# A change to a kernel

A Trainium2 kernel in Tile for eight cores. Each change is traced through the code before it is run; then its result is given, and at the end why.

## The inputs

From the reference program:

~~~python
kernel_name = 'mk_seq_postln_d2_jaxref_r4_3b41f1'
~~~

The reference program's inputs, by name, type and shape, before any split over the cores:

~~~text
L0_attn_hidden_states: bfloat16 [1, 4096, 256]
L0_attn_Wq: bfloat16 [256, 256]
L0_attn_bq: bfloat16 [256]
L0_attn_Wk: bfloat16 [256, 256]
L0_attn_bk: bfloat16 [256]
L0_attn_Wv: bfloat16 [256, 256]
L0_attn_bv: bfloat16 [256]
L0_ffn_Wg: bfloat16 [256, 8]
L0_ffn_Wu: bfloat16 [8, 256, 512]
L0_ffn_Wd: bfloat16 [8, 512, 256]
L0_ffn_W1: bfloat16 [256, 512]
L0_ffn_W2: bfloat16 [512, 256]
L1_attn_Wk: bfloat16 [256, 256]
L1_attn_Wv: bfloat16 [256, 256]
L1_attn_Wr: bfloat16 [256, 256]
L1_attn_Wo: bfloat16 [256, 256]
L1_attn_time_decay: bfloat16 [256]
L1_attn_time_first: bfloat16 [256]
L1_attn_mixer_scale: bfloat16 [256]
L1_attn_Wfc: bfloat16 [1024, 256]
L1_attn_Wmlp: bfloat16 [256, 1024]
L1_attn_mlp_scale: bfloat16 [256]
L1_ffn_Wg: bfloat16 [256, 8]
L1_ffn_bg: bfloat16 [8]
L1_ffn_W1: bfloat16 [8, 256, 1024]
L1_ffn_W2: bfloat16 [8, 256, 1024]
L1_ffn_W3: bfloat16 [8, 1024, 256]
~~~

## The kernel

This version passes the check below. Parts that the changes do not touch are left out, as marked.

~~~python
from contextlib import ExitStack
import concourse.bass as bass
from concourse import mybir
from concourse.kernels.custom_comms import mesh
from concourse.libnrt import TRN2_NUM_CORES_PER_NODE, PhysicalAddress, logical_to_physical_core_id
from concourse.replica_groups import get_dma_mask_from_physical
F32 = mybir.dt.float32
F16 = mybir.dt.float16
BF = mybir.dt.bfloat16
I32 = mybir.dt.int32
U32 = mybir.dt.uint32
A = mybir.ActivationFunctionType
X = mybir.AxisListType.X
OP = mybir.AluOpType
GROUPS = [list(range(8))]
CAP = 640
NEG = -30000.0
RSC = 1.0 / 64.0
def input_shard_spec():
    ax = ("core_a", "core_b", "hbm")
    return {
        "L1_ffn_W1": (ax, None, None),
        "L1_ffn_W2": (ax, None, None),
        "L1_ffn_W3": (ax, None, None),
    }
def kernel(tc, ins, outs):
    nc = tc.nc
    V, S, G, T = nc.vector, nc.scalar, nc.gpsimd, nc.tensor
    out = outs[0]
    with ExitStack() as es:
        cst = es.enter_context(tc.sbuf_pool(name="cst", bufs=1))
        wts = es.enter_context(tc.sbuf_pool(name="wts", bufs=1))
        act = es.enter_context(tc.sbuf_pool(name="act", bufs=1))
        wk = es.enter_context(tc.sbuf_pool(name="wk", bufs=2))
        ps = es.enter_context(tc.psum_pool(name="ps", bufs=1))
        def pst(tag, bufs, dt=F32):
            return ps.tile([128, 512 if dt == F32 else 1024], dt, name="p" + tag, tag=tag, bufs=bufs)
        def bs(dt=F32):
            return pst("s", 3, dt)
        def be(dt=F32):
            return pst("e", 3, dt)
        def sm(dt=F32):
            return pst("m", 2, dt)
        pid = nc.partition_id()
        esA = ExitStack()
        actA = esA.enter_context(tc.sbuf_pool(name="actA", bufs=1))
        sp_order = es.enter_context(ExitStack())
        sp_order.enter_context(tc.manual_schedule(engines={mybir.EngineType.SP}))
        hs = ins["L0_attn_hidden_states"]
        xn = act.tile([128, 6, 256], BF, name="xn")
        nc.sync.dma_start(out=xn[:, 0:4, :], in_=hs[0, bass.ds(pid * 512, 512), :].rearrange("(t p) c -> p t c", p=128))
        nc.scalar.dma_start(out=xn[0:64, 4, :], in_=hs[0, 0:64, :])
        nc.scalar.dma_start(out=xn[64:128, 4, :], in_=hs[0, 4032:4096, :])
        nc.sync.dma_start(out=xn[0:64, 5, :], in_=hs[0, bass.ds((pid * 512 + 4032) % 4096, 64), :])
        nc.sync.dma_start(out=xn[64:128, 5, :], in_=hs[0, bass.ds((pid * 512 + 512) % 4096, 64), :])
        def load(name, shape, pat, eng, **kw):
            t = wts.tile(shape, BF, name="w_" + name)
            eng.dma_start(out=t[:], in_=ins[name][:].rearrange(pat, **kw))
            return t
        wkk = load("L0_attn_Wk", [128, 2, 256], "(m p) i -> p m i", nc.scalar, p=128)
        wq = load("L0_attn_Wq", [128, 2, 256], "(m p) i -> p m i", nc.scalar, p=128)
        wv = load("L0_attn_Wv", [128, 2, 256], "(m p) i -> p m i", nc.scalar, p=128)
        qcb = cst.tile([128, 4], BF, name="qcb")
        V.memset(qcb[:], 0.0)
        bqv = ins["L0_attn_bq"][:].rearrange("(g j d) -> j d g", j=4, d=16)
        for j in range(4):
            nc.sync.dma_start(out=qcb[32 * j : 32 * j + 16, :], in_=bqv[j])
        bvb = cst.tile([128, 256], BF, name="bvb")
        nc.scalar.dma_start(out=bvb[:], in_=ins["L0_attn_bv"][:].rearrange("(o c) -> o c", o=1).to_broadcast([128, 256]))
        wl = {}
        def later(*names):
            for n in names:
                name, shape, pat = LATE[n]
                wl[n] = load(name, shape, pat, nc.sync, p=128)
        LATE = {
            "wg0": ("L0_ffn_Wg", [128, 2, 8], "(k p) e -> p k e"),
            "w1": ("L0_ffn_W1", [128, 2, 512], "(k p) f -> p k f"),
            "w2": ("L0_ffn_W2", [128, 4, 256], "(k p) f -> p k f"),
            "l1wk": ("L1_attn_Wk", [128, 2, 256], "(m p) i -> p m i"),
            "l1wv": ("L1_attn_Wv", [128, 2, 256], "(m p) i -> p m i"),
            "l1wr": ("L1_attn_Wr", [128, 2, 256], "(m p) i -> p m i"),
            "l1wo": ("L1_attn_Wo", [128, 2, 256], "(m p) i -> p m i"),
            "wfc": ("L1_attn_Wfc", [128, 8, 256], "(m p) i -> p m i"),
            "wmlp": ("L1_attn_Wmlp", [128, 2, 1024], "(m p) i -> p m i"),
# ... lines 85 to 89 left out
        wu = wts.tile([128, 8, 2, 512], BF, name="wu")
        wd = wts.tile([128, 8, 4, 256], BF, name="wd")
        def later_e(e0, e1):
            for e in range(e0, e1):
                nc.sync.dma_start(out=wu[:, e], in_=ins["L0_ffn_Wu"][e].rearrange("(k p) f -> p k f", p=128))
                nc.sync.dma_start(out=wd[:, e], in_=ins["L0_ffn_Wd"][e].rearrange("(k p) f -> p k f", p=128))
        vecs = wts.tile([128, 4, 2], BF, name="vecs")
# ... lines 97 to 99 left out
        idb = cst.tile([128, 128], BF, name="idb")
        idh = cst.tile([128, 128], F16, name="idh")
# ... lines 102 to 104 left out
        sel = cst.tile([128, 4, 4], F32, name="sel")
        G.memset(sel[:], 0.0)
        G.affine_select(out=sel[:], in_=sel[:], pattern=[[-1, 4], [-32, 4]], base=-16, channel_multiplier=1, compare_op=OP.not_equal, fill=1.0)
        ind = cst.tile([128, 4], F32, name="ind")
        V.tensor_reduce(out=ind[:], in_=sel[:], op=OP.add, axis=X)
        relt = cst.tile([128, 8, 8], F32, name="relt")
        G.iota(relt[:], pattern=[[1, 8], [-1, 8]], base=-1, channel_multiplier=0, allow_small_or_imprecise_dtypes=True)
        wqT = wts.tile([128, 2, 16, 32], BF, name="wqT")
        wkT = wts.tile([128, 2, 16, 32], BF, name="wkT")
        wvT = wts.tile([128, 2, 256], BF, name="wvT")
        G.memset(wkT[:], 0.0)
        G.memset(wqT[:], 0.0)
        Mq = actA.tile([128, 2, 16, 32], F16, name="Mq")
        Qz = actA.tile([128, 4, 4, 640], F16, name="Qz")
        for g in range(4):
            for j in range(4):
                (G if g == 2 else V).memset(Qz[:, g, j], 0.0)
        G.memset(Mq[:], 0.0)
        idf = cst.tile([128, 128], F32, name="idf")
        G.tensor_copy(idf[:], idb[:])
        va = actA.tile([128, 10, 16, 17], F16, name="va")
        G.memset(va[:, :, :, 16:17], 1.0)
        rel = cst.tile([128, 8], F32, name="rel")
        V.tensor_copy(rel[:], relt[:, bass.ds(pid, 1), :].rearrange("p o r -> p (o r)"))
        is0 = cst.tile([128, 1], F32, name="is0")
        V.tensor_scalar(out=is0[:], in0=rel[:, 0:1], scalar1=-1.0, scalar2=None, op0=OP.is_equal)
        is7 = cst.tile([128, 1], F32, name="is7")
        V.tensor_scalar(out=is7[:], in0=rel[:, 7:8], scalar1=-1.0, scalar2=None, op0=OP.is_equal)
        km = cst.tile([128, 4], F32, name="km")
        V.tensor_scalar(out=km[:, 0:1], in0=ind[:, 3:4], scalar1=NEG, scalar2=None, op0=OP.mult)
        V.tensor_scalar(out=km[:, 1:2], in0=ind[:, 2:3], scalar1=NEG, scalar2=None, op0=OP.mult)
        for i, f in ((2, is0), (3, is7)):
            V.tensor_scalar(out=km[:, i : i + 1], in0=ind[:, 1:2], scalar1=f[:, 0:1], scalar2=NEG, op0=OP.mult, op1=OP.mult)
            V.tensor_tensor(out=km[:, i : i + 1], in0=km[:, i : i + 1], in1=ind[:, 0:1], op=OP.add)
        mh = cst.tile([128, 8], F32, name="mh")
        V.memset(mh[:], -0.5)
        def rstd_of(dst, var, eps, eng=None):
            n = dst.shape[-1]
            t = wk.tile([128, 8], F32, name="rst_t", tag="rst_t", bufs=6)
            (G if eng is None else eng).tensor_scalar(out=t[:, 0:n], in0=var, scalar1=eps, scalar2=None, op0=OP.add)
            G.tensor_tensor(out=dst, in0=t[:, 0:n], in1=mh[:, 0:n], op=OP.pow)
        def layernorm(dst, src):
            st = wk.tile([128, 6], F32, name="ln_st", tag="ln_st", bufs=4)
            mv = wk.tile([128, 2], F32, name="ln_mv", tag="ln_mv", bufs=4)
            rs = wk.tile([128, 1], F32, name="ln_rs", tag="ln_rs", bufs=4)
            V.bn_stats(st[:], src)
            V.bn_aggr(mv[:], st[:])
            rstd_of(rs[:], mv[:, 1:2], 1e-5)
            V.tensor_scalar(out=dst, in0=src, scalar1=mv[:, 0:1], scalar2=rs[:, 0:1], op0=OP.subtract, op1=OP.mult)
        def wT(w, mt, kt, dst_of, dt=BF):
            for k in range(kt):
                for m0 in range(0, mt, 8):
                    n = min(8, mt - m0)
                    tpp = sm(dt)
                    for m in range(n):
                        T.transpose(tpp[:, m * 128 : (m + 1) * 128], w[:, m0 + m, k * 128 : (k + 1) * 128], (idb if dt == BF else idh)[:])
                    dst_of(k, m0 * 128, tpp[:, 0 : n * 128], n * 128)
        def wT2(w):
            tpp = sm(BF)
            for k in range(2):
                for m in range(2):
                    T.transpose(tpp[:, k * 256 + m * 128 : k * 256 + (m + 1) * 128], w[:, m, k * 128 : (k + 1) * 128], idb[:])
            return tpp[:, 0:512]
        xT = actA.tile([128, 2, 768], BF, name="xT")
# ... lines 169 to 173 left out
        for k in range(2):
            (V.tensor_copy if k else S.copy)(xT[:, k, 64:576].rearrange("p (t c) -> p t c", t=4), tv[:, k])
        tp = be(BF)
        for t in range(2):
# ... lines 178 to 186 left out
        qc = cst.tile([128, 4], F32, name="qc")
        G.tensor_copy(qc[:], qcb[:])
        qcm = cst.tile([128, 2, 4], F32, name="qcm")
        for hf in range(2):
            G.tensor_scalar(out=qcm[:, hf], in0=qc[:], scalar1=ind[:, 1:2], scalar2=ind[:, 2 + hf : 3 + hf], op0=OP.add, op1=OP.add)
        KT = actA.tile([128, 4, 768], F16, name="KT")
        KE = actA.tile([128, 4, 4, 2, 64], F16, name="KE")
        Q0 = actA.tile([128, 4, 640], F16, name="Q0")
        for g in range(4):
            wk_ = wkT[:].rearrange("p k h r -> p k (h r)")[:, :, g * 128 : (g + 1) * 128]
            wq_ = wqT[:].rearrange("p k h r -> p k (h r)")[:, :, g * 128 : (g + 1) * 128]
            b1, b2, b3 = bs(), bs(), be()
            for k in range(2):
                T.matmul(b1[:], lhsT=wk_[:, k], rhs=xT[:, k, 0:512], start=k == 0, stop=k == 1)
# ... lines 201 to 204 left out
            for k in range(2):
                T.matmul(b3[:], lhsT=wq_[:, k], rhs=xT[:, k, 64:576], start=k == 0, stop=k == 1)
            V.tensor_scalar(out=KT[:, g, 64:128], in0=b1[:, 64:128], scalar1=km[:, 2:3], scalar2=None, op0=OP.add)
            S.activation(out=KT[:, g, 128:512], in_=b1[:, 128:512], func=A.Identity, bias=ind[:, 0:1])
            V.tensor_scalar(out=KT[:, g, 0:64], in0=b1[:, 0:64], scalar1=ind[:, 0:1], scalar2=None, op0=OP.add)
            V.tensor_scalar(out=KT[:, g, 512:576], in0=b2[:, 0:64], scalar1=km[:, 3:4], scalar2=None, op0=OP.add)
            V.tensor_scalar(out=KT[:, g, 576:768], in0=b2[:, 64:256], scalar1=ind[:, 0:1], scalar2=None, op0=OP.add)
            V.tensor_scalar(out=Q0[:, g, 512:640], in0=b2[:, 256:384], scalar1=qc[:, g : g + 1], scalar2=None, op0=OP.add)
            for hf in range(2):
                S.activation(
                    out=Q0[:, g, 0:512].rearrange("p (t u c) -> p u t c", u=2, c=64)[:, hf],
                    in_=b3[:].rearrange("p (t u c) -> p u t c", u=2, c=64)[:, hf],
                    func=A.Identity,
                    bias=qcm[:, hf, g : g + 1],
                )
# ... lines 220 to 222 left out
        def finish_q(i, mx, gh, late=False):
            mq = Mq[:, i % 2, 8 * gh : 8 * gh + 8]
            V.tensor_scalar(out=mq[:, :, 16:17], in0=mx[:, 2 * gh : 2 * gh + 2].rearrange("p g (j o) -> p (g j) o", o=1), scalar1=-1.0, scalar2=None, op0=OP.mult)
            tq = bs(F16) if late else sm(F16)
            for g in range(2):
                T.transpose(tq[:, g * 128 : (g + 1) * 128], mq[:, 4 * g : 4 * g + 4, :].rearrange("p h r -> p (h r)"), idh[:])
            mt = wk.tile([128, 2, 128], F16, name="mt", tag="mt", bufs=3)
            (V.tensor_copy if late else S.copy)(mt[:].rearrange("p g c -> p (g c)"), tq[:, 0:256])
            for j in range(4):
                r = slice(32 * j + 16, 32 * j + 17)
                nc.sync.dma_start(out=Qz[r, 2 * gh : 2 * gh + 2, j, i * 128 : i * 128 + 128], in_=mt[r, :, :])
        def av(i, keys, vtiles):
            n = len(keys(0))
            o = sm()
            for g in range(4):
                e = wk.tile([128, 4, 512], F16, name="E", tag="E", bufs=2)
                for c, kk in enumerate(keys(g)):
                    b = be()
                    T.matmul(b[:], lhsT=kk, rhs=Qz[:, g, :, i * 128 : i * 128 + 128], start=True, stop=True)
                    S.activation(out=e[:, c], in_=b[:], func=A.Exp, scale=0.25)
                for j in range(4):
                    h = g * 4 + j
# ... lines 245 to 247 left out
        def new_max():
            return wk.tile([128, 4, 4], F32, name="mx", tag="mx", bufs=3)
        def vsrc(i, k):
            if i == 0:
                return xT[:, k, 640:768]
            if i < 5:
                return xT[:, k, 64 + (i - 1) * 128 : 64 + i * 128]
        def vproj(i2):
            b = sm()
            for u in range(2):
                if i2 * 2 + u == 9:
                    continue
                i, o = i2 * 2 + u, slice(u * 256, u * 256 + 256)
                if i < 5:
                    for k in range(2):
                        T.matmul(b[:, o], lhsT=vsrc(i, k), rhs=wvT[:, k, :], start=k == 0, stop=k == 1)
                else:
                    for hf in range(2):
                        c = (i - 5) * 128 + hf * 192
                        for k in range(2):
                            T.matmul(b[64 * hf : 64 * hf + 64, o], lhsT=xT[:, k, c : c + 64], rhs=wvT[:, k, :], start=k == 0, stop=k == 1, tile_position=(0, 64 * hf))
            n = 1 if i2 == 4 else 2
            S.copy(va[:, i2 * 2 : i2 * 2 + n, :, 0:16], b[:, 0 : n * 256].rearrange("p (u h d) -> p u h d", u=n, d=16))
        bgh = wts.tile([128, 8], BF, name="bgh")
        nc.sync.dma_start(out=bgh[:], in_=ins["L1_ffn_bg"][:].rearrange("(o c) -> o c", o=1).to_broadcast([128, 8]))
        xres = act.tile([128, 4, 256], F32, name="xres")
        for t in range(4):
            G.tensor_tensor(out=xres[:, t], in0=xn[:, t], in1=bvb[:], op=OP.add)
        v32 = wts.tile([128, 4, 2], F32, name="v32")
        V.tensor_copy(v32[:], vecs[:])
        kT_ = wts.tile([128, 2, 256], BF, name="kT_")
        vT_ = wts.tile([128, 2, 256], BF, name="vT_")
        rT_ = wts.tile([128, 2, 256], BF, name="rT_")
        oT_ = wts.tile([128, 2, 256], F16, name="oT_")
        fcT = wts.tile([128, 2, 1024], BF, name="fcT")
        mpT = wts.tile([128, 8, 256], F16, name="mpT")
        dgs = wts.tile([128, 2, 2, 128], BF, name="dgs")
        for i in range(2):
            for m in range(2):
                V.tensor_scalar(out=dgs[:, i, m], in0=idb[:], scalar1=v32[:, 2 + i, m : m + 1], scalar2=None, op0=OP.mult)
        def prepT(w, dst, k, n):
            def go():
                p = sm(BF)
                for m in range(n):
                    T.transpose(p[:, m * 128 : (m + 1) * 128], w[:, m, k * 128 : (k + 1) * 128], idb[:])
                S.copy(dst[:, k, :], p[:, 0 : n * 128])
            return go
        def prepT2(w, dst):
            def go():
                S.copy(dst[:].rearrange("p k c -> p (k c)"), wT2(w))
            return go
        def prepS(w, dst, k, i):
            def go():
                p = sm()
                for u in range(2):
                    for m in range(2):
                        T.matmul(p[:, u * 256 + m * 128 : u * 256 + m * 128 + 128], lhsT=w[:, m, (k + u) * 128 : (k + u + 1) * 128], rhs=dgs[:, i, m], start=True, stop=True)
                S.copy(dst[:, k : k + 2].rearrange("p u c -> p (u c)"), p[:])
            return go
# ... lines 307 to 310 left out
        for h in range(16):
            g, j = h // 4, h % 4
            b = bs()
            if h < 8:
                r = slice(32 * j, 32 * j + 32)
                T.matmul(b[:], lhsT=Q0[r, g, 512:640], rhs=KT[r, g, 64:576], start=True, stop=True, tile_position=(32 * j, 0))
            else:
                T.matmul(b[:], lhsT=Qz[:, g, j, 512:640], rhs=KT[:, g, 64:576], start=True, stop=True)
            V.tensor_reduce(out=mxf[:, g, j : j + 1], in_=b[:], op=OP.max, axis=X)
# ... lines 320 to 323 left out
            if h in (5, 9):
                for g in range(0, 2) if h == 5 else range(2, 4):
                    for hf in range(2):
                        S.activation(
                            out=KE[:, g, :, hf, :],
                            in_=KT[:, g, hf * 192 : hf * 192 + 512].rearrange("p (a c) -> p a c", c=128)[:, :, 0:64],
                            func=A.Identity,
                            bias=km[:, hf : hf + 1],
                        )
            if h % 8 == 7:
                finish_q(4, mxf, h // 8)
        def local_max(p, late=False):
            mx = new_max()
            for h in range(16):
                b = bs()
                g, j = h // 4, h % 4
                q = Qz[:, g, j, p * 128 : p * 128 + 128]
                T.matmul(b[:, 0:128], lhsT=q, rhs=KT[:, g, 640:768], start=True, stop=True)
                T.matmul(b[:, 128:256], lhsT=q, rhs=KT[:, g, 64 + p * 128 : 192 + p * 128], start=True, stop=True)
                T.matmul(b[:, 256:384], lhsT=q, rhs=KE[:, g, p].rearrange("q a c -> q (a c)"), start=True, stop=True)
                V.tensor_reduce(out=mx[:, g, j : j + 1], in_=b[:, 0:384], op=OP.max, axis=X)
                if preps and h % 4 == 3:
                    preps.pop(0)()
                if h % 8 == 7:
                    finish_q(p, mx, h // 8, late)
        local_max(1)
        later_e(4, 6)
        ee = wts.tile([128, 2], F32, name="ee")
        eu = wts.tile([128, 2], F32, name="eu")
        ew = wts.tile([128, 2], F32, name="ew")
        S.activation(out=ee[:], in_=v32[:, 0], func=A.Exp)
        V.tensor_scalar(out=ee[:], in0=ee[:], scalar1=-1.0, scalar2=None, op0=OP.mult)
        S.activation(out=eu[:], in_=v32[:, 1], func=A.Exp)
        S.activation(out=ew[:], in_=ee[:], func=A.Exp)
        it = wts.tile([128, 512], F32, name="it")
        G.iota(it[:], pattern=[[1, 512]], base=0, channel_multiplier=0, allow_small_or_imprecise_dtypes=True)
        dec = wts.tile([128, 2, 512], F32, name="dec")
        cwt = wts.tile([128, 2, 8], F32, name="cwt")
        relc = wts.tile([128, 8], F32, name="relc")
        relm = wts.tile([128, 8], F32, name="relm")
        V.tensor_scalar(out=relc[:], in0=rel[:], scalar1=0.0, scalar2=512.0, op0=OP.max, op1=OP.mult)
        V.tensor_scalar(out=relm[:], in0=rel[:], scalar1=0.0, scalar2=None, op0=OP.is_ge)
        for m in range(2):
            S.activation(out=dec[:, m], in_=it[:], func=A.Exp, scale=ee[:, m : m + 1])
            S.activation(out=cwt[:, m], in_=relc[:], func=A.Exp, scale=ee[:, m : m + 1])
            V.tensor_tensor(out=cwt[:, m], in0=cwt[:, m], in1=relm[:], op=OP.mult)
        of = av(4, lambda g: [KT[:, g, 64 + kt * 128 : 192 + kt * 128] for kt in range(4)], (1, 2, 3, 4))
        pk = actA.tile([128, 16, 18], F32, name="pk")
        V.tensor_copy(pk[:, :, 0:17], of)
        mxh = actA.tile([128, 4, 4], F16, name="mxh")
        V.tensor_scalar(out=mxh[:], in0=mxf[:], scalar1=-1.0, scalar2=None, op0=OP.mult)
        V.tensor_copy(pk[:, :, 17].rearrange("p (g j) -> p g j", j=4), mxh[:])
        pka = actA.tile([128, 8, 288], F32, name="pka")
        mesh.tile_mesh_allgather_device(tc, pka[:], pk[:].rearrange("p h d -> p (h d)"), "R P F -> S P R F", replica_groups=GROUPS)
        ctx = act.tile([128, 4, 256], F32, name="ctx", tag="ctx")
        def local_ctx(p):
            olv = av(p, lambda g: [KT[:, g, 640:768], KT[:, g, 64 + p * 128 : 192 + p * 128], KE[:, g, p].rearrange("q a c -> q (a c)")], (0, 1 + p, 5 + p))
            rc = wk.tile([128, 16, 1], F32, name="rc", tag="rc", bufs=2)
            V.reciprocal(rc[:], olv[:, :, 16:17])
            V.tensor_tensor(out=ctx[:, p].rearrange("p (h d) -> p h d", d=16), in0=olv[:, :, 0:16], in1=rc[:].to_broadcast([128, 16, 16]), op=OP.mult)
        x1 = act.tile([128, 4, 256], F32, name="x1")
        x1T32 = act.tile([128, 2, 512], F32, name="x1T32", tag="xT32")
        HALVES = ((1, 2), (0, 3))
        POS = {1: 0, 2: 1, 0: 2, 3: 3}
        x1T = [act.tile([128, 2, 256], F16, name=f"x1T{i}") for i in range(2)]
        def to_T(src, t, late):
            b = sm()
            for k in range(2):
                T.transpose(b[:, k * 128 : (k + 1) * 128], src[:, k * 128 : (k + 1) * 128], idf[:])
            bv_ = b[:, 0:256].rearrange("p (k c) -> p k c", k=2)
            (V.tensor_copy if late else S.copy)(x1T[POS[t] // 2][:, :, POS[t] % 2 * 128 : POS[t] % 2 * 128 + 128], bv_)
            V.tensor_copy(x1T32[:, :, t * 128 : (t + 1) * 128], bv_)
        def post(t, late=False):
            V.tensor_tensor(out=ctx[:, t], in0=ctx[:, t], in1=xres[:, t], op=OP.add)
            layernorm(x1[:, t], ctx[:, t])
            to_T(x1[:, t], t, late)
        local_max(2)
        later_e(6, 8)
        local_ctx(1)
        local_max(0)
        later("wg1")
        local_ctx(2)
        post(1)
        post(2)
        wg0, w1, w2 = (wl[n] for n in ("wg0", "w1", "w2"))
        wg32 = wts.tile([128, 2, 8], F32, name="wg32")
        V.tensor_copy(wg32[:], wg0[:])
        def top2_weights(dl, w1_, w2_, n):
            ed = wk.tile([128, 4, 1], F32, name="ed")
            S.activation(out=ed[:, 0:n], in_=dl, func=A.Tanh, scale=0.5)
            V.tensor_scalar(out=w1_, in0=ed[:, 0:n], scalar1=-0.5, scalar2=0.5, op0=OP.mult, op1=OP.add)
            V.tensor_scalar(out=w2_, in0=ed[:, 0:n], scalar1=0.5, scalar2=0.5, op0=OP.mult, op1=OP.add)
        cw = act.tile([128, 4, 8], F32, name="cw0")
        acc = act.tile([128, 4, 256], F32, name="acc")
        def gate0(half):
            b = sm()
            for u, t in enumerate(half):
                for k in range(2):
                    T.matmul(b[:, u * 8 : u * 8 + 8], lhsT=x1T32[:, k, t * 128 : (t + 1) * 128], rhs=wg32[:, k, :], start=k == 0, stop=k == 1)
            lg = wk.tile([128, 2, 8], F32, name="lg")
            mx8 = wk.tile([128, 2, 8], F32, name="mx8")
            m1 = wk.tile([128, 2, 8], F32, name="m1")
            m12 = wk.tile([128, 2, 8], F32, name="m12")
            dl = wk.tile([128, 2, 1], F32, name="dl")
            V.tensor_copy(lg[:], b[:, 0:16].rearrange("p (t e) -> p t e", e=8))
            for u in range(2):
                V.max(mx8[:, u], lg[:, u])
            V.tensor_tensor(out=dl[:], in0=mx8[:, :, 1:2], in1=mx8[:, :, 0:1], op=OP.subtract)
            V.tensor_tensor(out=m1[:], in0=lg[:], in1=mx8[:, :, 0:1].to_broadcast([128, 2, 8]), op=OP.is_ge)
            V.tensor_tensor(out=m12[:], in0=lg[:], in1=mx8[:, :, 1:2].to_broadcast([128, 2, 8]), op=OP.is_ge)
            V.tensor_tensor(out=m12[:], in0=m12[:], in1=m1[:], op=OP.subtract)
            return m1, m12, dl
        def weigh0(half, gate):
            m1, m12, dl = gate
            wa = wk.tile([128, 2, 1], F32, name="wa")
            wb = wk.tile([128, 2, 1], F32, name="wb")
            top2_weights(dl[:], wa[:], wb[:], 2)
            for u, t in enumerate(half):
                V.tensor_scalar(out=m1[:, u], in0=m1[:, u], scalar1=wa[:, u], scalar2=None, op0=OP.mult)
                V.scalar_tensor_tensor(out=cw[:, t], in0=m12[:, u], scalar=wb[:, u], in1=m1[:, u], op0=OP.mult, op1=OP.add)
        hTs = {}
        def up0(hi, e):
            up = w1[:] if e < 0 else wu[:, e]
            hT = act.tile([128, 4, 256], F16, name="hT", tag="hT", bufs=3)
            for f2 in range(2):
                b = be()
                for u in range(2):
                    f = f2 * 2 + u
                    for k in range(2):
                        T.matmul(b[:, u * 256 : u * 256 + 256], lhsT=up[:, k, f * 128 : (f + 1) * 128], rhs=x1T[hi][:, k, :], start=k == 0, stop=k == 1)
                S.activation(out=hT[:, f2 * 2 : f2 * 2 + 2].rearrange("p u c -> p (u c)"), in_=b[:], func=A.Gelu)
            hTs[hi, e] = hT
        def down0(hi, e, bank):
            dn = w2[:] if e < 0 else wd[:, e]
            hT = hTs.pop((hi, e))
            b = bank()
            for u, t in enumerate(HALVES[hi]):
                for f in range(4):
                    T.matmul(b[:, u * 256 : u * 256 + 256], lhsT=hT[:, f, u * 128 : (u + 1) * 128], rhs=dn[:, f, :], start=f == 0, stop=f == 3)
            for u, t in enumerate(HALVES[hi]):
                o = b[:, u * 256 : u * 256 + 256]
                if e < 0:
                    V.tensor_tensor(out=acc[:, t], in0=o, in1=x1[:, t], op=OP.add)
                else:
                    V.scalar_tensor_tensor(out=acc[:, t], in0=o, scalar=cw[:, t, e : e + 1], in1=acc[:, t], op0=OP.mult, op1=OP.add)
        def ffn0(hi, e0, e1, bank):
            for e in range(e0, e1):
                if e < 7:
                    up0(hi, e + 1)
                down0(hi, e, bank)
        later("fw1", "fw2", "fw3")
        sp_order.close()
        by_hand = ExitStack()
        by_hand.enter_context(tc.manual_schedule(engines={mybir.EngineType.Activation}))
        g0 = gate0(HALVES[0])
        local_ctx(0)
        pv = pka[:].rearrange("p r (h d) -> p r h d", d=18)
        Mx = actA.tile([128, 16], F32, name="Mx")
        V.tensor_reduce(out=Mx[:], in_=pv[:, :, :, 17].rearrange("p r h -> p h r"), op=OP.min, axis=X)
        dm = actA.tile([128, 8, 16], F32, name="dm")
        V.tensor_tensor(out=dm[:], in0=Mx[:].unsqueeze(1).to_broadcast([128, 8, 16]), in1=pv[:, :, :, 17], op=OP.subtract)
        S.activation(out=dm[:], in_=dm[:], func=A.Exp, scale=0.25)
        local_max(3, late=True)
        up0(0, -1)
        up0(0, 0)
        weigh0(HALVES[0], g0)
        ffn0(0, -1, 1, sm)
        def merged(t):
            rows, flag = (slice(0, 64), is0) if t == 0 else (slice(64, 128), is7)
            V.tensor_tensor(out=cfl[rows], in0=cfl[rows], in1=ctx[rows, t], op=OP.subtract)
            V.scalar_tensor_tensor(out=ctx[rows, t], in0=cfl[rows], scalar=flag[rows, 0:1], in1=ctx[rows, t], op0=OP.mult, op1=OP.add)
            post(t, True)
        ffn0(0, 1, 2, sm)
        ffn0(0, 2, 5, sm)
        for r in range(8):
            V.tensor_tensor(out=pv[:, r, :, 0:17], in0=pv[:, r, :, 0:17], in1=dm[:, r].unsqueeze(2).to_broadcast([128, 16, 17]), op=OP.mult)
            if r:
                V.tensor_tensor(out=pv[:, 0, :, 0:17], in0=pv[:, 0, :, 0:17], in1=pv[:, r, :, 0:17], op=OP.add)
        fs = pv[:, 0]
        rc = wk.tile([128, 16, 1], F32, name="rc", tag="rc", bufs=2)
        V.reciprocal(rc[:], fs[:, :, 16:17])
        cf = actA.tile([128, 16, 16], F32, name="cf")
        V.tensor_tensor(out=cf[:], in0=fs[:, :, 0:16], in1=rc[:].to_broadcast([128, 16, 16]), op=OP.mult)
        cfl = cf[:].rearrange("p h d -> p (h d)")
        merged(0)
        local_ctx(3)
        ffn0(0, 5, 8, sm)
        merged(3)
        g0 = gate0(HALVES[1])
        up0(1, -1)
        up0(1, 0)
        weigh0(HALVES[1], g0)
        by_hand.close()
        esA.close()
        esC = ExitStack()
        actC = esC.enter_context(tc.sbuf_pool(name="actC", bufs=1, reuse_waits="tile"))
        wg1, fw1, fw2, fw3 = (wl[n] for n in ("wg1", "fw1", "fw2", "fw3"))
        wgc = wts.tile([128, 2, 8], F32, name="wgc")
        avg = cst.tile([128, 128], BF, name="avg")
        G.memset(avg[:], 1.0 / 256.0)
        b = sm()
        for k in range(2):
            T.matmul(b[:, 0:8], lhsT=avg[:], rhs=wg1[:, k, :], start=k == 0, stop=k == 1)
        V.tensor_tensor(out=wgc[:], in0=wg1[:], in1=b[:, 0:8].unsqueeze(1).to_broadcast([128, 2, 8]), op=OP.subtract)
        x2 = act.tile([128, 4, 256], F32, name="x2")
        nT = [actC.tile([128, 2, 256], F16, name=f"nT{i}") for i in range(2)]
        kv = actC.tile([128, 2, 512], F32, name="kv")
        st = actC.tile([128, 2, 513], F32, name="st")
        rg = actC.tile([128, 2, 512], F32, name="rg")
        rgd = actC.tile([128, 2, 512], F32, name="rgd")
        fin_st = act.tile([128, 2], F32, name="fin_st")
        fst = act.tile([128, 8, 2], F32, name="fst")
        V.memset(st[:, :, 0:1], 0.0)
        def tsel(a, hi):
            v = a.rearrange("p (t c) -> p t c", c=128)
            return v[:, 1:3] if hi == 0 else v[:, 0:4:3]
        def kvr(hi, after=lambda m: None):
            mv = wk.tile([128, 2, 2], F32, name="kmv", tag="kmv", bufs=2)
            rr = wk.tile([128, 2, 2], F32, name="krr", tag="krr", bufs=2)
            nm = wk.tile([128, 2], F32, name="knm", tag="knm", bufs=2)
            bst = wk.tile([128, 2, 6], F32, name="kst", tag="kst", bufs=2)
            ts = HALVES[hi]
            for u, t in enumerate(ts):
                V.bn_stats(bst[:, u], acc[:, t])
# ... lines 548 to 551 left out
            for u, t in enumerate(ts):
                n = actC.tile([128, 256], F16, name="rn", tag="rn", bufs=4)
                V.tensor_scalar(out=n[:], in0=acc[:, t], scalar1=mv[:, u, 0:1], scalar2=rr[:, 1, u : u + 1], op0=OP.subtract, op1=OP.mult)
                b = sm(F16)
                for k in range(2):
                    T.transpose(b[:, k * 128 : (k + 1) * 128], n[:, k * 128 : (k + 1) * 128], idh[:])
                S.copy(nT[hi][:, :, u * 128 : (u + 1) * 128], b[:, 0:256].rearrange("p (k c) -> p k c", k=2))
            V.scalar_tensor_tensor(out=nm[:], in0=mv[:, :, 0], scalar=-1.0, in1=rr[:, 0], op0=OP.mult, op1=OP.mult)
            for m in range(2):
                b = sm()
                for i_, w_ in enumerate((kT_, vT_)):
                    for k in range(2):
                        T.matmul(b[:, i_ * 256 : i_ * 256 + 256], lhsT=w_[:, k, m * 128 : (m + 1) * 128], rhs=nT[hi][:, k, :], start=k == 0, stop=k == 1)
                vs = actC.tile([128, 256], F32, name="vs", tag="vs", bufs=2)
                S.activation(out=vs[:], in_=b[:, 256:512], func=A.Copy, scale=RSC / 2)
                V.tensor_tensor(out=tsel(kv[:, m], hi), in0=b[:, 0:256].rearrange("p (t c) -> p t c", c=128), in1=vs[:].rearrange("p (t c) -> p t c", c=128), op=OP.mult)
                after(m)
            b = sm()
            for m in range(2):
                for k in range(2):
                    T.matmul(b[:, m * 256 : m * 256 + 256], lhsT=rT_[:, k, m * 128 : (m + 1) * 128], rhs=nT[hi][:, k, :], start=k == 0, stop=k == 1)
            for m in range(2):
                S.activation(out=tsel(rg[:, m], hi), in_=b[:, m * 256 : m * 256 + 256].rearrange("p (t c) -> p t c", c=128), func=A.Tanh, scale=0.5)
                V.scalar_tensor_tensor(out=tsel(rgd[:, m], hi), in0=tsel(rg[:, m], hi), scalar=1.0, in1=tsel(dec[:, m], hi), op0=OP.add, op1=OP.mult)
            for u, t in enumerate(ts):
                S.activation(out=x2[:, t], in_=acc[:, t], func=A.Identity, scale=rr[:, 0, u : u + 1], bias=nm[:, u : u + 1])
        tri = cst.tile([128, 128], BF, name="tri")
        G.memset(tri[:], 1.0)
        G.affine_select(out=tri[:], in_=tri[:], pattern=[[1, 128]], base=0, channel_multiplier=-1, compare_op=OP.is_ge, fill=0.0)
        ones = cst.tile([128, 128], BF, name="ones")
        G.memset(ones[:], 1.0)
        slot = cst.tile([128, 5], F32, name="slot")
        G.iota(slot[:], pattern=[[128, 5]], base=0, channel_multiplier=1, allow_small_or_imprecise_dtypes=True)
        tb = cst.tile([32, 1], F32, name="tb")
        G.iota(tb[:], pattern=[[0, 1]], base=0, channel_multiplier=128, allow_small_or_imprecise_dtypes=True)
        islh = cst.tile([32, 640], F16, name="islh")
        G.iota(islh[:], pattern=[[1, 640]], base=0, channel_multiplier=0, allow_small_or_imprecise_dtypes=True)
        cm = act.tile([32, 130], F16, name="cm")
        V.tensor_copy(cm[:, 129:130], tb[:])
        cum = act.tile([128, 33], BF, name="cum")
        V.memset(cum[:, 0:1], 0.0)
        ffn0(1, -1, 4, bs)
        kvr(0)
        ffn0(1, 4, 8, bs)
        x3 = act.tile([128, 4, 256], F32, name="x3")
        x3h = act.tile([128, 4, 256], F16, name="x3h")
        x3T = act.tile([128, 2, 512], F32, name="x3T", tag="xT32")
        bgb = wts.tile([128, 8], F32, name="bgb")
        V.tensor_copy(bgb[:], bgh[:])
        x3all = nc.dram_tensor("x3all", [4096, 256], F16, kind="Internal")
        x3v = x3all[:].rearrange("(r t p) c -> t r p c", r=8, t=4)
        lg1 = act.tile([128, 4, 8], F32, name="lg1")
        gst = act.tile([128, 4, 6], F32, name="gst")
        gmv = act.tile([128, 4, 2], F32, name="gmv")
        grs = act.tile([128, 4], F32, name="grs")
        mx81 = act.tile([128, 4, 8], F32, name="mx81")
        labh = act.tile([128, 4, 8], BF, name="labh")
        laball = act.tile([128, 32, 8], BF, name="laball")
        ET = mybir.EngineType
        hand = ExitStack()
        def warm(n):
            b = be()
            for _ in range(n):
                T.matmul(b[:], lhsT=idh[:], rhs=mpT[:, 0:2, :].rearrange("p u c -> p (u c)"), start=True, stop=True)
        hand.enter_context(tc.manual_schedule(engines={ET.PE, ET.Activation, ET.DVE, ET.Pool}))
        def scan(m):
            V.tensor_tensor_scan(out=st[:, m, 1:513], data0=ew[:, m : m + 1].to_broadcast([128, 512]), data1=kv[:, m], initial=0.0, op0=OP.mult, op1=OP.add)
# ... lines 619 to 627 left out
        car = act.tile([128, 2], F32, name="car")
        cj = act.tile([128, 2, 8], F32, name="cj")
        V.tensor_tensor(out=cj[:], in0=fst[:].rearrange("p r m -> p m r"), in1=cwt[:], op=OP.mult)
        V.tensor_reduce(out=car[:], in_=cj[:], op=OP.add, axis=X)
        rw = actC.tile([128, 2, 512], F16, name="rw")
        xm = act.tile([128, 4, 256], F32, name="xm", tag="ctx")
        n2T = actC.tile([128, 2, 512], F16, name="n2T")
        wo = [bs(), bs(), bs(), be()]
        junk = actC.tile([128, 256], F32, name="rj")
        sq2 = actC.tile([128, 4], F32, name="sq2")
        rs2 = actC.tile([128, 4], F32, name="rs2")
        n2 = [actC.tile([128, 256], F16, name="rn", tag="rn", bufs=4) for t in range(4)]
        def mix(t):
            for k in range(2):
                T.matmul(wo[t][:, 0:256], lhsT=rw[:, k, t * 128 : (t + 1) * 128], rhs=oT_[:, k, :], start=k == 0, stop=k == 1)
            V.scalar_tensor_tensor(out=xm[:, t], in0=wo[t][:, 0:256], scalar=1.0 / RSC, in1=x2[:, t], op0=OP.mult, op1=OP.add)
            S.activation(out=junk[:], in_=xm[:, t], func=A.Square, scale=1.0 / 16.0, accum_out=sq2[:, t : t + 1])
        def rms(t):
            rstd_of(rs2[:, t : t + 1], sq2[:, t : t + 1], 1e-6, V)
        def scaled(t):
            V.tensor_scalar(out=n2[t][:], in0=xm[:, t], scalar1=rs2[:, t : t + 1], scalar2=None, op0=OP.mult)
            b = sm(F16)
            for k in range(2):
                T.transpose(b[:, k * 128 : (k + 1) * 128], n2[t][:, k * 128 : (k + 1) * 128], idh[:])
            S.copy(n2T[:, :, t * 128 : (t + 1) * 128], b[:, 0:256].rearrange("p (k c) -> p k c", k=2))
# ... lines 653 to 669 left out
        h2 = actC.tile([128, 8, 512], F16, name="h2")
        lrs = {}
        def m1(f):
            b = be()
            for k in range(2):
                T.matmul(b[:], lhsT=fcT[:, k, f * 128 : (f + 1) * 128], rhs=n2T[:, k, :], start=k == 0, stop=k == 1)
            lr = actC.tile([128, 512], F16, name="lr", tag="lr", bufs=5)
            S.activation(out=lr[:], in_=b[:], func=A.Copy, scale=0.5)
            V.tensor_tensor(out=lr[:], in0=b[:], in1=lr[:], op=OP.max)
            lrs[f] = lr
        def m1s(f):
            if f % 2:
                S.activation(out=h2[:, f], in_=lrs[f][:], func=A.Square)
            else:
                V.tensor_tensor(out=h2[:, f], in0=lrs[f][:], in1=lrs[f][:], op=OP.mult)
        ym = [bs(), bs(), bs(), sm()]
        def m2(f):
            for t in range(4):
                T.matmul(ym[t][:, 0:256], lhsT=h2[:, f, t * 128 : (t + 1) * 128], rhs=mpT[:, f, :], start=f == 0, stop=f == 7)
        for f in range(12):
            if f < 8:
                m1(f)
            if 0 < f < 9 and f % 2:
                m1s(f - 1)
            if 2 < f < 10 and f % 2:
                m1s(f - 2)
            if f >= 4:
                m2(f - 4)
        with tc.collective(replica_groups=GROUPS, shared_outs=[x3all[:], laball[:]], sems=5) as cc:
# ... lines 699 to 715 left out
            def gate(ts):
                for t in ts:
                    b = sm()
                    for k in range(2):
                        T.matmul(b[:, 0:8], lhsT=x3T[:, k, t * 128 : t * 128 + 128], rhs=wgc[:, k, :], start=k == 0, stop=k == 1)
                    V.scalar_tensor_tensor(out=lg1[:, t], in0=b[:, 0:8], scalar=grs[:, t : t + 1], in1=bgb[:], op0=OP.mult, op1=OP.add)
                for t in ts:
                    V.max(mx81[:, t], lg1[:, t])
                for t in ts:
                    V.tensor_tensor(out=labh[:, t], in0=lg1[:, t], in1=mx81[:, t, 1:2].to_broadcast([128, 8]), op=OP.is_ge)
            def x3to(t):
                V.tensor_scalar(out=x3h[:, t], in0=xm[:, t], scalar1=gmv[:, t, 0:1], scalar2=grs[:, t : t + 1], op0=OP.subtract, op1=OP.mult)
            def send(t):
                incs[t] = cc.remote_dma_broadcast_einops(x3v[t], x3h[:, t], remote_sem=cc.sems[t], repeat="R p c -> S R p c")
# ... lines 730 to 740 left out
        esC.close()
        actD = es.enter_context(tc.sbuf_pool(name="actD", bufs=1, reuse_waits="tile"))
        nmr = act.tile([128, 4], F32, name="nmr")
        V.scalar_tensor_tensor(out=nmr[:], in0=gmv[:, :, 0], scalar=-1.0, in1=grs[:], op0=OP.mult, op1=OP.mult)
        warm(7)
        lown = act.tile([128, 32], BF, name="lown")
        V.tensor_copy(lown[:], laball[:, :, bass.ds(pid, 1)].rearrange("p t o -> p (t o)"))
        V.tensor_tensor_scan(out=cum[:, 1:33], data0=ones[:, 0:32], data1=lown[:], initial=0.0, op0=OP.mult, op1=OP.add)
        b = sm()
        T.matmul(b[0:32, 0:128], lhsT=lown[:], rhs=tri[:], start=True, stop=True)
        for i in range(2):
            T.matmul(b[0:32, 128 + i : 129 + i], lhsT=cum[:, i : i + 32], rhs=ones[:, 0:1], start=True, stop=True)
        pe_ = act.tile([32, 2], F32, name="pe_")
        V.tensor_copy(pe_[:], b[0:32, 128:130])
        S.copy(cm[:, 0:128], b[0:32, 0:128])
        for t in range(4):
            S.activation(out=x3[:, t], in_=xm[:, t], func=A.Identity, scale=grs[:, t : t + 1], bias=nmr[:, t : t + 1])
        oh = act.tile([32, 640], F16, name="oh")
        oh2 = act.tile([32, 640], F16, name="oh2")
        def onehot(c):
            V.tensor_scalar(out=oh2[:, c], in0=islh[:, c], scalar1=pe_[:, 1:2], scalar2=None, op0=OP.is_ge)
            V.scalar_tensor_tensor(out=oh[:, c], in0=islh[:, c], scalar=pe_[:, 0:1], in1=oh2[:, c], op0=OP.is_ge, op1=OP.subtract)
        onehot(slice(0, 128))
        V.tensor_scalar(out=cm[:, 128:129], in0=pe_[:, 0:1], scalar1=1023.0, scalar2=None, op0=OP.min)
        tok = act.tile([128, 5], F32, name="tok")
        jnk = act.tile([128, 128], F32, name="jnk")
        rl = act.tile([128, 5], F32, name="rl")
        toki = act.tile([128, 5], I32, name="toki")
        xg = actD.tile([128, 5, 256], F16, name="xg")
        xgT = actD.tile([128, 2, 640], F16, name="xgT")
        def find(s0, n):
            b, c = bs(), sm()
            for i in range(n):
                h = oh[:, (s0 + i) * 128 : (s0 + i + 1) * 128]
# ... lines 775 to 782 left out
            for s in range(s0, s0 + n):
                G.indirect_dma_start(out=xg[:, s, :], out_offset=None, in_=x3all[:], in_offset=bass.IndirectOffsetOnAxis(ap=toki[:, s : s + 1].bitcast(U32), axis=0))
        find(0, 1)
        onehot(slice(128, 640))
        find(1, 4)
        warm(2)
        eall = nc.dram_tensor("eall", [5120, 256], F16, kind="Internal")
        ev = eall[:].rearrange("(r s p) c -> s r p c", r=8, s=5)
        hm = actD.tile([128, 8, 640], F16, name="hm")
        eo = actD.tile([128, 5, 256], F16, name="eo")
        fin = actD.tile([128, 4, 256], BF, name="fin")
        fa = [actD.tile([128, 7, 256], BF, name=f"fa{t}") for t in range(4)]
        eps = cst.tile([128, 1], F32, name="eps")
        G.memset(eps[:], 1e-5)
        with tc.collective(replica_groups=GROUPS, shared_outs=[eall[:]] + [f[:] for f in fa], sems=9) as cc:
            incs = []
            for s in range(5):
                sc = slice(s * 128, (s + 1) * 128)
                b = sm(F16)
                for k in range(2):
                    T.transpose(b[:, k * 128 : (k + 1) * 128], xg[:, s, k * 128 : (k + 1) * 128], idh[:])
                V.tensor_copy(xgT[:, :, sc], b[:, 0:256].rearrange("p (k c) -> p k c", k=2))
                for f4 in range(2):
                    b1, b2 = be(), bs()
                    for w_, b in ((fw1, b1), (fw2, b2)):
                        for i in range(4):
                            f = f4 * 4 + i
                            for k in range(2):
                                T.matmul(b[:, i * 128 : i * 128 + 128], lhsT=w_[:, k, f * 128 : (f + 1) * 128], rhs=xgT[:, k, sc], start=k == 0, stop=k == 1)
                    sl = actD.tile([128, 512], F32, name="sl", tag="sl", bufs=2)
                    S.activation(out=sl[:], in_=b1[:], func=A.Silu)
                    V.tensor_tensor(out=hm[:, f4 * 4 : f4 * 4 + 4, sc], in0=b2[:].rearrange("p (f c) -> p f c", f=4), in1=sl[:].rearrange("p (f c) -> p f c", f=4), op=OP.mult)
                b = sm()
                for f in range(8):
                    T.matmul(b[:, 0:256], lhsT=hm[:, f, sc], rhs=fw3[:, f, :], start=f == 0, stop=f == 7)
                S.copy(eo[:, s], b[:, 0:256])
                incs.append(cc.remote_dma_broadcast_einops(ev[s], eo[:, s], remote_sem=cc.sems[s], repeat="R p c -> S R p c"))
                if s == 0:
                    cin = bs()
                    T.matmul(cin[:, 0:256], lhsT=tri[:], rhs=laball[:].rearrange("p t e -> p (t e)"), start=True, stop=True)
                    T.matmul(cin[:, 256:512], lhsT=ones[:], rhs=laball[:].rearrange("p t e -> p (t e)"), start=True, stop=True)
                    cins = actD.tile([128, 2, 8, 32], F32, name="cins")
                    V.tensor_copy(cins[:].rearrange("p a e t -> p a t e"), cin[:].rearrange("p (a t e) -> p a t e", a=2, e=8))
                    pre = actD.tile([128, 8, 33], F32, name="pre")
                    V.memset(pre[:, :, 0:1], 0.0)
                    one32 = cst.tile([128, 32], F32, name="one32")
# ... lines 829 to 831 left out
                    lab = actD.tile([128, 4, 8], F32, name="lab")
                    n1 = actD.tile([128, 4, 8], F32, name="n1")
                    dl1 = actD.tile([128, 4, 1], F32, name="dl1")
                    wa1 = actD.tile([128, 4, 1], F32, name="wa1")
                    wb1 = actD.tile([128, 4, 1], F32, name="wb1")
# ... lines 837 to 840 left out
                    ecol = cst.tile([128, 4, 8], F32, name="ecol")
                    G.iota(ecol[:], pattern=[[0, 4], [640, 8]], base=-1, channel_multiplier=0, allow_small_or_imprecise_dtypes=True)
                    rank_ = actD.tile([128, 4, 8], F32, name="rank_")
                    V.tensor_tensor(out=rank_[:], in0=cins[:, 0, :, bass.ds(pid * 4, 4)].rearrange("p e t -> p t e"), in1=pre[:, :, bass.ds(pid * 4, 4)].rearrange("p e t -> p t e"), op=OP.add)
                    val = actD.tile([128, 4, 8], F32, name="val")
# ... lines 846 to 848 left out
                    n2 = actD.tile([128, 4, 8], F32, name="n2")
                    V.tensor_tensor(out=n2[:], in0=lab[:], in1=n1[:], op=OP.subtract)
                    gi = actD.tile([128, 2, 4], F32, name="gi")
                    gw = actD.tile([128, 2, 4], F32, name="gw")
                    tmp = actD.tile([128, 4, 8], F32, name="tmp")
# ... lines 854 to 859 left out
                    gii = actD.tile([128, 2, 4], I32, name="gii")
# ... lines 861 to 865 left out
            sq = actD.tile([128, 5], F32, name="sq")
# ... lines 867 to 869 left out
            for t in range(4):
                for i in range(2):
                    yg = actD.tile([128, 256], F16, name="yg", tag="yg", bufs=8)
                    G.indirect_dma_start(out=yg[:], out_offset=None, in_=eall[:], in_offset=bass.IndirectOffsetOnAxis(ap=gii[:, i, t : t + 1].bitcast(U32), axis=0))
                    ygs.append(yg)
            fmv = actD.tile([128, 4, 2], F32, name="fmv")
            fbs = actD.tile([128, 4, 6], F32, name="fbs")
            frs = actD.tile([128, 4], F32, name="frs")
            def norm(t):
                V.reciprocal(frs[:, t : t + 1], sq[:, t : t + 1])
                V.tensor_scalar(out=fin[:, t], in0=x3[:, t], scalar1=fmv[:, t, 0:1], scalar2=frs[:, t : t + 1], op0=OP.subtract, op1=OP.mult)
# ... lines 881 to 903 left out
~~~

## The check

Each version is built for the chip and then run in the instruction-level simulator with its race detector on. The run must end, and the outputs must be finite and agree with the reference within bounds. A version can fail by a data race, a semaphore race, a deadlock, NaN or inf, wrong values, a read of memory that it has not written, or a refusal by the build. The simulator fills memory that was never written with NaN and refuses most reads of bytes that still belong to an earlier tile. Tile gives a tile its slot at its first write; tiles of one tag take their slots in the order in which the code first writes them, while other ready work may be reordered; a deadlock over slots is found when the kernel is built.

## Change 1, to the kernel above

~~~diff
--- before.py
+++ after.py
@@ -54,7 +54,8 @@
         nc.sync.dma_start(out=xn[0:64, 5, :], in_=hs[0, bass.ds((pid * 512 + 4032) % 4096, 64), :])
         nc.sync.dma_start(out=xn[64:128, 5, :], in_=hs[0, bass.ds((pid * 512 + 512) % 4096, 64), :])
         def load(name, shape, pat, eng, **kw):
-            t = wts.tile(shape, BF, name="w_" + name)
+            raw = {"tag": "raw", "bufs": 2} if name in ("L1_attn_Wfc", "L1_attn_Wmlp") else {}
+            t = wts.tile(shape, BF, name="w_" + name, **raw)
             eng.dma_start(out=t[:], in_=ins[name][:].rearrange(pat, **kw))
             return t
         wkk = load("L0_attn_Wk", [128, 2, 256], "(m p) i -> p m i", nc.scalar, p=128)
@@ -442,16 +443,22 @@
                 V.tensor_scalar(out=m1[:, u], in0=m1[:, u], scalar1=wa[:, u], scalar2=None, op0=OP.mult)
                 V.scalar_tensor_tensor(out=cw[:, t], in0=m12[:, u], scalar=wb[:, u], in1=m1[:, u], op0=OP.mult, op1=OP.add)
         hTs = {}
+        hT2 = [None]
         def up0(hi, e):
             up = w1[:] if e < 0 else wu[:, e]
-            hT = act.tile([128, 4, 256], F16, name="hT", tag="hT", bufs=3)
+            if hi == 0 and e < 3:
+                if e % 2:
+                    hT2[0] = wts.tile([128, 2, 4, 256], F16, name="hT2", tag="raw", bufs=2)
+                hT = hT2[0][:, (e + 1) % 2]
+            else:
+                hT = act.tile([128, 4, 256], F16, name="hT", tag="hT", bufs=3)[:]
             for f2 in range(2):
                 b = be()
                 for u in range(2):
                     f = f2 * 2 + u
                     for k in range(2):
                         T.matmul(b[:, u * 256 : u * 256 + 256], lhsT=up[:, k, f * 128 : (f + 1) * 128], rhs=x1T[hi][:, k, :], start=k == 0, stop=k == 1)
-                S.activation(out=hT[:, f2 * 2 : f2 * 2 + 2].rearrange("p u c -> p (u c)"), in_=b[:], func=A.Gelu)
+                S.activation(out=hT[:, f2 * 2 : f2 * 2 + 2, :].rearrange("p u c -> p (u c)"), in_=b[:], func=A.Gelu)
             hTs[hi, e] = hT
         def down0(hi, e, bank):
             dn = w2[:] if e < 0 else wd[:, e]
@@ -484,17 +491,19 @@
         V.tensor_tensor(out=dm[:], in0=Mx[:].unsqueeze(1).to_broadcast([128, 8, 16]), in1=pv[:, :, :, 17], op=OP.subtract)
         S.activation(out=dm[:], in_=dm[:], func=A.Exp, scale=0.25)
         local_max(3, late=True)
-        up0(0, -1)
-        up0(0, 0)
+        for e in range(-1, 4):
+            up0(0, e)
         weigh0(HALVES[0], g0)
-        ffn0(0, -1, 1, sm)
+        for e in range(-1, 1):
+            down0(0, e, bs)
+        local_ctx(3)
+        for e in range(1, 4):
+            down0(0, e, bs)
         def merged(t):
             rows, flag = (slice(0, 64), is0) if t == 0 else (slice(64, 128), is7)
             V.tensor_tensor(out=cfl[rows], in0=cfl[rows], in1=ctx[rows, t], op=OP.subtract)
             V.scalar_tensor_tensor(out=ctx[rows, t], in0=cfl[rows], scalar=flag[rows, 0:1], in1=ctx[rows, t], op0=OP.mult, op1=OP.add)
             post(t, True)
-        ffn0(0, 1, 2, sm)
-        ffn0(0, 2, 5, sm)
         for r in range(8):
             V.tensor_tensor(out=pv[:, r, :, 0:17], in0=pv[:, r, :, 0:17], in1=dm[:, r].unsqueeze(2).to_broadcast([128, 16, 17]), op=OP.mult)
             if r:
@@ -506,9 +515,12 @@
         V.tensor_tensor(out=cf[:], in0=fs[:, :, 0:16], in1=rc[:].to_broadcast([128, 16, 16]), op=OP.mult)
         cfl = cf[:].rearrange("p h d -> p (h d)")
         merged(0)
-        local_ctx(3)
-        ffn0(0, 5, 8, sm)
         merged(3)
+        up0(0, 4)
+        for e in range(4, 8):
+            if e < 7:
+                up0(0, e + 1)
+            down0(0, e, bs)
         g0 = gate0(HALVES[1])
         up0(1, -1)
         up0(1, 0)
~~~

### Trace

1. The diff, in its order.
 - `load`: `L1_attn_Wfc` and `L1_attn_Wmlp` move to tag `raw`, `bufs=2`, in pool `wts`.
 - `up0`: for `hi == 0 and e < 3` the hidden tile is half of `hT2` (`wts`, tag `raw`). Otherwise it is an AP of the `act` tag `hT`, three slots. The Gelu output slice gains a `:`.
 - Main sequence: five `up0` calls before `weigh0`. `down0` for -1 and 0, then `local_ctx(3)`, then `down0` for 1 to 3, on tag `s` where tag `m` was used. `ffn0(0, 1, 2, sm)` and `ffn0(0, 2, 5, sm)` go.
 - After `merged(0)`: `merged(3)` comes at once, and experts 4 to 7 follow with `bs`.

2. Sizes of tag `raw`. `Wfc` [128, 8, 256] BF is 8*256*2 = 4096 B per partition. `Wmlp` [128, 2, 1024] BF is 4096 B. `hT2` [128, 2, 4, 256] F16 is 2*4*256*2 = 4096 B. Two slots hold 8192 B, the same as the two private tiles before. Tag `hT` keeps three slots, so SBUF does not grow.

3. Indices in `up0`. In Python `-1 % 2` is 1, so e = -1 makes a new `hT2` and takes half 0. e = 0 keeps the tile and takes half 1. e = 1 makes the second tile, half 0; e = 2 takes its half 1. e = 3 fails `e < 3` and takes tag `hT`. The stored value is an AP bound at the time of the call, so rebinding `hT2[0]` at e = 1 leaves `hTs[0, -1]` and `hTs[0, 0]` on the first tile.

4. Shapes. `hT2[0][:, i]` is [128, 4, 256]. `hT[:, f2 * 2 : f2 * 2 + 2, :]` is [128, 2, 256], flattened to 512, matching the bank. `down0` reads `hT[:, f, u * 128 : (u + 1) * 128]`, [128, 128], as lhsT. Two Gelu writes, f 0-1 and 2-3, cover all four f before any reader. Operands stay F16 in SBUF written by ScalarE, legal for both engines.

5. Does the first `hT2` overwrite `Wfc` while something still needs it? First writes of tag `raw` come in code order: the two weight loads, then `hT2` at e = -1, then `hT2` at e = 1. The third tile needs one weight tile released by all its readers. The weights reach `fcT` and `mpT` through the `prepT`/`prepS` closures, which are run by `preps.pop(0)()`, in `local_max` up to four per call. `local_max(1)`, `(2)`, `(0)` and `(3)` all stand before `up0(0, -1)`: up to 16 pops there. The construction of `preps` (lines 307 to 310) is left out, as is any extra pop at 320 to 323. `fcT` needs two `prepT` calls of n = 8, and `mpT`'s eight k planes need four `prepS` calls or eight `prepT` calls. With the four small L1 matrices, each one call through `prepT2` or `prepS`, the total is 10, or 14 at most, within 16. No printed line uses `wl["wfc"]` or `wl["wmlp"]` later; the late unpacking names only `wg1, fw1, fw2, fw3`.

6. Can that slot wait close a cycle with ScalarE, which is under `manual_schedule` from `by_hand`? The Gelu of e = -1 waits for PE transposes or matmuls of the preps. Those need the weight DMA, `idb` or `dgs`, and a slot of tag `m` freed by the preps' own `S.copy`. Every such `S.copy` precedes the Gelu in code. All edges point backward. The weight DMAs sit in the SP order as first and second users of the two slots, so they wait for no release.

7. Tag `hT`, three slots, by trips: e = 3 in s0, 4 in s1, 5 in s2, 6 in s0 (needs `down0(0, 3)`, which is coded before `up0(0, 4)`), 7 in s1 (needs `down0(0, 4)`, coded in the preceding trip). Then (1, -1) takes s2 after `down0(0, 5)`, and (1, 0) takes s0 after `down0(0, 6)`. `ffn0(1, -1, 4, bs)` runs `up0(1, 0)` once more in s1 after `down0(0, 7)`. The first (1, 0) has no reader and releases after its Gelus. Then (1, 1) can take the slot that this release frees, without waiting for `down0(1, -1)`. No allocation waits on a reader coded after it.

8. Expert coverage for half 0: up at -1, 0, 1, 2, 3, then 4, 5, 6, 7; the loop at e = 7 does no up. Down at -1, 0 | 1, 2, 3 | 4, 5, 6, 7. Each key is produced once and popped once. `acc` is created at e = -1 from `x1[:, 1]` and `x1[:, 2]`, which `post(1)` and `post(2)` wrote. `cw` comes from `weigh0`, coded before `down0(0, 0)`.

9. PSUM. `down0` takes one tag `s` bank, fills columns 0-255 through a complete group and then 256-511 through another. The PSUM page of the Trainium skill says a start clears bits over the whole bank but not data, so a finished first group survives the second start. VectorE frees the bank. Its `cw` operand depends on `weigh0`'s Tanh, which follows the Gelus of e = -1 to 3. Those need only tag `e` banks and the `raw`/`hT` slots, never a `down0` bank. So full `s` banks cannot hold up the Tanh.

10. Tag `e` and ScalarE order: ten banks for five `up0`, twelve for `local_ctx(3)` (three key blocks, four g), then `up0(0, 4)`. ScalarE drains them in the same order. In tag `m`, `local_ctx(3)` holds one of two banks through its four g trips, whose scores use `be()`. The release is by the `rc` and `ctx` reads. The part of `av` at 245 to 247 is left out; its call is unchanged.

11. Does `local_ctx(3)`, moved earlier, read anything unset? It uses `Qz` columns 384 to 511, whose running maximum comes from `local_max(3, late=True)`, coded earlier. `KE[:, g, 3]` and `va` tiles 0, 4 and 8 are long written. It writes `ctx[:, 3]`, needed only by `merged(3)`. Tag `rc`: local 0, local 3, then the merge; each is read before the third allocation. Clean.

12. `merged(3)` ahead of experts 4 to 7: `cfl` exists, `merged(0)` touches rows 0-63 and `merged(3)` rows 64-127. `post` writes `x1T[1]`, `x1T32` and `x1[:, 3]`; experts of half 0 read `x1T[0]` and `acc` slots 1 and 2. Disjoint. `gate0(HALVES[1])` still follows both.

13. Weighing. The riskiest new access is the first Gelu into `hT2` over a raw weight. It is closed by the `preps.pop(0)()` calls, the last of which is coded before `up0(0, -1)`, together with the slot release that waits for those reads. Slots, banks and indices all resolve backward. What remains open is the unseen list of preps. The forecast is that the version passes.

Verdict before the run: it passes the check (chance of passing: 87 in 100).

### Result

The version passed the check.

## Why change 1 passed

A near version was refused by the build:

~~~text
ValueError: Not enough space for pool "actA" with 57.03125 kb per partition, max_allocated=0 in MemoryType.SB. There was 52.5625 kb per partition left
Pool allocated at kernel.py:46
~~~

From that version to this one:

~~~diff
--- before.py
+++ after.py
@@ -55,5 +55,6 @@
         nc.sync.dma_start(out=xn[64:128, 5, :], in_=hs[0, bass.ds((pid * 512 + 512) % 4096, 64), :])
         def load(name, shape, pat, eng, **kw):
-            t = wts.tile(shape, BF, name="w_" + name)
+            raw = {"tag": "raw", "bufs": 2} if name in ("L1_attn_Wfc", "L1_attn_Wmlp") else {}
+            t = wts.tile(shape, BF, name="w_" + name, **raw)
             eng.dma_start(out=t[:], in_=ins[name][:].rearrange(pat, **kw))
             return t
@@ -443,7 +444,13 @@
                 V.scalar_tensor_tensor(out=cw[:, t], in0=m12[:, u], scalar=wb[:, u], in1=m1[:, u], op0=OP.mult, op1=OP.add)
         hTs = {}
+        hT2 = [None]
         def up0(hi, e):
             up = w1[:] if e < 0 else wu[:, e]
-            hT = act.tile([128, 4, 256], F16, name="hT", tag="hT", bufs=6)
+            if hi == 0 and e < 3:
+                if e % 2:
+                    hT2[0] = wts.tile([128, 2, 4, 256], F16, name="hT2", tag="raw", bufs=2)
+                hT = hT2[0][:, (e + 1) % 2]
+            else:
+                hT = act.tile([128, 4, 256], F16, name="hT", tag="hT", bufs=3)[:]
             for f2 in range(2):
                 b = be()
@@ -452,5 +459,5 @@
                     for k in range(2):
                         T.matmul(b[:, u * 256 : u * 256 + 256], lhsT=up[:, k, f * 128 : (f + 1) * 128], rhs=x1T[hi][:, k, :], start=k == 0, stop=k == 1)
-                S.activation(out=hT[:, f2 * 2 : f2 * 2 + 2].rearrange("p u c -> p (u c)"), in_=b[:], func=A.Gelu)
+                S.activation(out=hT[:, f2 * 2 : f2 * 2 + 2, :].rearrange("p u c -> p (u c)"), in_=b[:], func=A.Gelu)
             hTs[hi, e] = hT
         def down0(hi, e, bank):
~~~

The change keeps five hidden tiles of half 0 alive at once: `for e in range(-1, 4):` runs every `up0(0, e)` before the first `down0`. The easiest place to break was SBUF space. Each hidden tile is [128, 4, 256] F16, 2048 B per partition.

The near version held them with `tag="hT", bufs=6`, three slots more than the passing kernel's three, which is 6 KiB. The message gives 57.03125 kb wanted for `actA` and 52.5625 left, short by 4.46875. The tested version returns to `bufs=3`, so 58.5625 kb would be left, 1.53125 spare (computed, not printed).

Four of the five tiles then live in two `hT2` tiles under `tag="raw", bufs=2`. `Wfc`, `Wmlp` and `hT2` are 4096 B each, so the tag costs the 8192 B that the two weights took before.

The reuse is sound if the weights' last readers come first. Those run through `preps.pop(0)()`, whose last call precedes `up0(0, -1)`, and Tile makes the new tile wait for the old one's release. The list of preps is not printed; the pass shows that the wait could be met.

The deciding rule, that pools must fit in the partition, comes from the message; the sizes come from the code.

On a chip. No chip run of this version is shown, and a pass in the simulator leaves that open.

The trace in hindsight. The forecast was right. Step 2 decided it: two 4096 B slots replace two private 4096 B tiles, and `hT` stays at three slots.

Step 7 is false in "needs `down0(0, 4)`, coded in the preceding trip": `down0(0, 4)` is in trip e = 4 and `up0(0, 7)` in trip e = 6, two trips later. The order it needs still holds.

Step 6 names too few releases when it says that a tag `m` slot is "freed by the preps' own `S.copy`". `finish_q`, `av`, `to_T` and `gate0` take tag `m` banks too, and some of those are freed by VectorE, such as the bank of `local_ctx(0)` before `local_max(3, late=True)`. Those reads are also coded earlier, so the conclusion stands.

Step 5's "14 at most" rested on a guess about left-out lines; `prepT` for the four small matrices would make 4*2 + 2 + 8 = 18, more than the 16 printed pops. Step 10 leaned on the unprinted end of `av`. The pass settles that the `raw` slots are released in time in the build and the simulator.

To carry over. When a reordering keeps more tiles alive and a dead weight's slot is reused for them, add the shared tag's bytes against the space left in the partition, and check that the weight's last reader is coded before the new tile's first write.
